# Two-layer graph attention network over windows of 125 target nodes

A Trainium2 kernel in Tile, and a series of changes to it. Each change is traced through the code, then its result is given.

Nodes are handled in windows of 125 targets, and each window's edges fill `CAP` blocks of 128 slots, taken four blocks at a time as the entries of `GROUPS`. In `fast_l0` GpSimd gathers key and value rows into `kvp`, ScalarE widens one-hots into `ot`, TensorE expands queries into `qe`, Vector forms scores and weighted values, and TensorE sums them per target into `acc`. `prologue` and `node_phase` are generators in a first-in first-out `Background`, advanced one step by each `tick` and forced by `finish`. The framework places all semaphores, a tile waits at its first write for a free slot of its tag, and `tc.manual_schedule()` leaves each engine its instructions in written order. A second layer does the same with a softmax, and a general path exists beside the fast one.

## The inputs

The reference program's inputs, by name, type and shape:

~~~text
x: float32 [3125, 256]
src: int32 [103125]
dst: int32 [103125]
L0_gnn_Wq: float32 [256, 256]
L0_gnn_bq: float32 [256]
L0_gnn_Wk: float32 [256, 256]
L0_gnn_bk: float32 [256]
L0_gnn_Wv: float32 [256, 256]
L0_gnn_bv: float32 [256]
L0_gnn_Wp: float32 [256, 256]
L0_gnn_bp: float32 [256]
L0_gnn_ln_g: float32 [256]
L0_gnn_ln_b: float32 [256]
L0_gnn_W1: float32 [1024, 256]
L0_gnn_b1: float32 [1024]
L0_gnn_W2: float32 [256, 1024]
L0_gnn_b2: float32 [256]
L1_gnn_W_s: float32 [256, 256]
L1_gnn_W_t: float32 [256, 256]
L1_gnn_W_attn: float32 [1, 256]
L1_gnn_W_fc: float32 [256, 256]
L1_gnn_b_fc: float32 [256]
~~~

## The kernel

This version passes the check below. Parts that the changes do not touch are left out, as marked.

~~~python
import math
from contextlib import ExitStack
import concourse.bass as bass
import concourse.tile as tile
from concourse import mybir
from concourse.bass import ds
from concourse._compat import with_exitstack
F32 = mybir.dt.float32
F32R = mybir.dt.float32r
BF16 = mybir.dt.bfloat16
I32 = mybir.dt.int32
AF = mybir.ActivationFunctionType
OP = mybir.AluOpType
AX = mybir.AxisListType
PSUM = bass.MemoryType.PSUM
DRAM = bass.MemoryType.DRAM
EXP_LN = "natural_log_exp_and_others"
P = 128
NB = 125
H = 8
HD = 32
EPS = 1e-5
CLIP = 10.0
DEN_LO = 1e-25
DEN_HI = 1e30
EMAX = 75.0
def col(ap1d):
    return ap1d.rearrange("(p o) -> p o", o=1)
@with_exitstack
def tile_gnn(ctx: ExitStack, tc: tile.TileContext, x, src, dst,
# ... lines 31 to 33 left out
    N, C = x.shape
    E = src.shape[0]
    FF = W1.shape[0]
    NW = N // NB
    EB = E // NB
    SL = CAP * P
    NS = NW * CAP
    NHI = -(-N // P)
    H3 = 3 * NHI
    KC = C // P
    FC = FF // P
    TW = C + 2
    SW = 2 * C + 2
    QS = 1.0 / math.sqrt(HD)
    SCLIP = CLIP * math.sqrt(HD)
    assert NW * NB == N and EB * NB == E and KC == 2 and CAP % 2 == 0 and SL <= E
    const = ctx.enter_context(tc.tile_pool(name="const", bufs=1))
    dram = ctx.enter_context(tc.tile_pool(name="dram", bufs=1, space=DRAM))
    ctx.enter_context(tc.manual_schedule())
    kv_d = dram.tile([N, 2 * C], F32, name="kv_d")
    drow_d = dram.tile([NW, SL], BF16, name="drow_d")
    lrow_d = dram.tile([NW, SL], BF16, name="lrow_d")
    tab_d = dram.tile([N, SW], F32, name="tab_d")
    t_d = dram.tile([N, 2 * TW], F32, name="t_d")
    xe_d = dram.tile([NW, P, CAP, C], F32, name="xe_d")
    ident = const.tile([P, P], F32, name="ident")
    jp = const.tile([P, P], I32, name="jp")
    nc.gpsimd.iota(jp, pattern=[[1, P]], base=0, channel_multiplier=-1)
    nc.vector.tensor_scalar(ident, jp, 0.0, None, op0=OP.is_equal)
    iota_f = const.tile([P, P], F32, name="iota_f")
    nc.gpsimd.iota(iota_f, pattern=[[1, P]], base=0, channel_multiplier=0,
                   allow_small_or_imprecise_dtypes=True)
    iota_b = const.tile([P, P], BF16, name="iota_b")
    nc.vector.tensor_copy(iota_b, iota_f)
    iota_p = const.tile([P, 1], F32, name="iota_p")
    nc.gpsimd.iota(iota_p, pattern=[[0, 1]], base=0, channel_multiplier=1,
                   allow_small_or_imprecise_dtypes=True)
    iota_n = const.tile([P, 1], F32, name="iota_n")
    nc.vector.tensor_scalar(iota_n, iota_p, -1.0, 1.0, op0=OP.mult, op1=OP.add)
    wbase = const.tile([P, NW], F32, name="wbase")
    nc.gpsimd.iota(wbase, pattern=[[NB, NW]], base=0, channel_multiplier=0,
                   allow_small_or_imprecise_dtypes=True)
    ones_c = const.tile([P, 1], F32, name="ones_c")
    nc.vector.memset(ones_c, 1.0)
    ones_r = const.tile([2, P], F32, name="ones_r")
    nc.vector.tensor_scalar(ones_r.bitcast(F32R), iota_f[:2], 0.0, None, op0=OP.is_ge)
    eps_c = const.tile([P, 1], F32, name="eps_c")
    nc.vector.memset(eps_c, EPS)
    c15 = const.tile([P, 1], F32, name="c15")
    nc.vector.memset(c15, 1.5)
    identb = const.tile([P, P], BF16, name="identb")
    nc.vector.tensor_copy(identb, ident)
    WkvT = const.tile([P, KC, 2 * C], F32, name="WkvT")
    WqT = const.tile([P, KC, C], F32, name="WqT")
    WpT = const.tile([P, KC, C], F32, name="WpT")
    W1T = const.tile([P, KC, FF], F32, name="W1T")
    W2T = const.tile([P, FC, C], F32, name="W2T")
    WsT = const.tile([P, KC, C], F32, name="WsT")
    WtT = const.tile([P, KC, TW], F32, name="WtT")
    WfcT = const.tile([P, KC, C], F32, name="WfcT")
    brow = const.tile([2, 4, C], F32, name="brow")
    b1p = const.tile([P, FC], F32, name="b1p")
    wat = const.tile([P, C], F32, name="wat")
    srcI = const.tile([P, NS], I32, name="srcI")
    rel = const.tile([P, NS], F32, name="rel")
    inw = const.tile([P, NS], F32, name="inw")
    flags = const.tile([1, 4], F32, name="flags")
    nc.vector.memset(flags, 0.0)
    def transpose_weight(wn, rows, dst_of, ps_pool, pool):
        R = rows // P
        cols = wn.shape[2]
        for k in range(cols // P):
            for r0 in range(0, R, 4):
                n = min(4, R - r0)
                ps = ps_pool.tile([P, 4, P], F32, name="wtp", bufs=2)
                for r in range(n):
                    nc.tensor.transpose(ps[:, r, :], wn[:, r0 + r, k * P:(k + 1) * P], ident)
                nc.scalar.activation(dst_of(k, r0 * P, n * P),
                                     ps[:, :n, :].rearrange("p r c -> p (r c)"), AF.Copy)
    with tc.tile_pool(name="su", bufs=2) as su, tc.tile_pool(name="sups", bufs=2, space=PSUM) as sups:
        def load_w(W, name):
            rows, cols = W.shape
            t = su.tile([P, rows // P, cols], F32, name=name, bufs=1)
            nc.sync.dma_start(t, W.rearrange("(r p) c -> p r c", p=P))
            return t
        dstI = su.tile([NB, EB], I32, name="dstI", bufs=1)
        nc.sync.dma_start(dstI, dst.rearrange("(p e) -> p e", p=NB))
        wk_n = load_w(Wk, "wk_n")
        wv_n = load_w(Wv, "wv_n")
        xin = su.tile([NB, NW, C], F32, name="xin", bufs=1)
        xv = x.rearrange("(w p) c -> p w c", p=NB)
        w0 = 0
        while w0 < NW:
            w1 = min(NW, w0 + 5)
            nc.sync.dma_start(xin[:, w0:w1, :], xv[:, w0:w1, :])
            w0 = w1
        bkv = su.tile([NB, 2, C], F32, name="bkv", bufs=1)
        nc.scalar.dma_start(bkv[:, 0, :], bk.partition_broadcast(NB))
        nc.scalar.dma_start(bkv[:, 1, :], bv.partition_broadcast(NB))
        bro = su.tile([2, 2, 4, C], F32, name="bro", bufs=1)
        for i, b in enumerate((bq, bp, b2, b_fc)):
            nc.scalar.dma_start(bro[:, 0, i, :], b.partition_broadcast(2))
        nc.scalar.dma_start(wat, W_attn[0].partition_broadcast(P))
        nc.vector.tensor_copy(bro[:, 1].bitcast(F32R), bro[:, 0])
        nc.vector.scalar_tensor_tensor(bro[:, 0], bro[:, 1], -1.0, bro[:, 0], op0=OP.mult, op1=OP.add)
        nc.vector.tensor_scalar(bro[:, 0], bro[:, 0], iota_p[:2], None, op0=OP.mult)
        nc.vector.tensor_scalar(bro[:, 1], bro[:, 1], iota_n[:2], None, op0=OP.mult)
        nc.vector.tensor_tensor(brow.bitcast(F32R), bro[:, 0], bro[:, 1], op=OP.add)
        transpose_weight(wk_n, C, lambda k, l, n: WkvT[:, k, l:l + n], sups, su)
        transpose_weight(wv_n, C, lambda k, l, n: WkvT[:, k, C + l:C + l + n], sups, su)
        dstF = su.tile([NB, EB], F32, name="dstF", bufs=1)
        nc.vector.tensor_copy(dstF, dstI)
        cnt = su.tile([NB, NW], F32, name="cnt", bufs=1)
        nc.vector.memset(cnt, 0.0)
        scr = su.tile([NB, EB], F32, name="scr", bufs=1)
        for w in range(1, NW):
            nc.vector.tensor_scalar(scr, dstF, float(NB * w), 0.0, op0=OP.is_lt, op1=OP.add,
                                    accum_out=cnt[:, w:w + 1])
        pso = sups.tile([1, NW], F32, name="misc", bufs=1)
        nc.tensor.matmul(pso, ones_c[:NB], cnt, start=True, stop=True)
        offI = su.tile([1, NW], I32, name="offI", bufs=1)
        nc.vector.tensor_scalar(offI, pso, float(E - SL), None, op0=OP.min)
        WG = 5
        for g0 in range(0, NW, WG):
            g1 = min(NW, g0 + WG)
            n = g1 - g0
            si = su.tile([CAP, WG, P], I32, name="si")
            di = su.tile([CAP, WG, P], I32, name="di")
# ... lines 162 to 165 left out
            sf = su.tile([CAP, WG, P], F32, name="sf")
            df = su.tile([CAP, WG, P], F32, name="df")
            nc.vector.tensor_copy(sf[:, :n], si[:, :n])
            nc.vector.tensor_tensor(df[:, :n], di[:, :n],
                                    wbase[:CAP, g0:g1, None].to_broadcast([CAP, n, P]), op=OP.subtract)
            nc.vector.tensor_scalar(df[:, :n], df[:, :n], -1.0, float(NB + 1), op0=OP.max, op1=OP.min)
            db = su.tile([CAP, WG, P], BF16, name="db")
            nc.vector.tensor_copy(db[:, :n], df[:, :n])
            nc.sync.dma_start(drow_d[g0:g1].rearrange("w (j p) -> j w p", p=P), db[:, :n])
            lI = su.tile([CAP, WG, P], I32, name="lI")
            nc.vector.tensor_scalar(lI[:, :n], si[:, :n], P - 1, None, op0=OP.bitwise_and)
            lb = su.tile([CAP, WG, P], BF16, name="lb")
            nc.vector.tensor_copy(lb[:, :n], lI[:, :n])
            nc.sync.dma_start(lrow_d[g0:g1].rearrange("w (j p) -> j w p", p=P), lb[:, :n])
            ps = sups.tile([P, 2, WG * CAP], F32, name="idxp", bufs=1)
# ... lines 181 to 186 left out
        for w in range(NW):
            if w % 2 == 0:
                m = min(2, NW - w)
                psx = sups.tile([P, 2, KC, NB], F32, name="psx")
                for i in range(m):
# ... lines 192 to 194 left out
                xT = su.tile([P, 2, KC, NB], F32, name="xT")
                nc.scalar.activation(xT[:, :m], psx[:, :m], AF.Copy)
            ps = sups.tile([NB, 2 * C], F32, name="pskv")
            for k in range(KC):
                nc.tensor.matmul(ps, xT[:, w % 2, k, :], WkvT[:, k, :], start=(k == 0), stop=(k == KC - 1))
            kvt = su.tile([NB, 2 * C], F32, name="kvt", bufs=3)
            nc.vector.tensor_tensor(kvt, ps, bkv.rearrange("p a c -> p (a c)"), op=OP.add)
# ... lines 202 to 204 left out
        cov = su.tile([P, 1], F32, name="cov", bufs=1)
        nc.vector.tensor_reduce(cov, inw, AX.X, OP.add)
        psc = sups.tile([1, 1], F32, name="misc", bufs=1)
# ... lines 208 to 215 left out
        wn = su.tile([P, KC, FF], F32, name="w2_n", bufs=1)
# ... lines 217 to 222 left out
        wn = load_w(W_fc, "wf_n")
        transpose_weight(wn, C, lambda k, l, n: WfcT[:, k, l:l + n], sups, su)
        cols = su.tile([P, KC, 3], F32, name="cols", bufs=1)
        nc.scalar.dma_start(cols[:, :, 0], ln_g.rearrange("(k p) -> p k", p=P))
        nc.scalar.dma_start(cols[:, :, 1], ln_b.rearrange("(k p) -> p k", p=P))
        nc.scalar.dma_start(cols[:, :, 2], W_attn[0].rearrange("(k p) -> p k", p=P))
        b1c = su.tile([P, FC], F32, name="b1c", bufs=1)
        nc.scalar.dma_start(b1c, b1.rearrange("(f p) -> p f", p=P))
        psb = sups.tile([P, FC], F32, name="misc", bufs=1)
# ... lines 232 to 236 left out
        for k in range(KC):
            nc.vector.tensor_scalar(W1T[:, k, :], W1T[:, k, :], cols[:, k, 0:1], None, op0=OP.mult)
        psu = sups.tile([P, KC], F32, name="misc", bufs=1)
        for k in range(KC):
# ... lines 241 to 243 left out
        nc.vector.memset(WtT[:, :, C:], 0.0)
        nc.vector.tensor_scalar(WtT[:, :, C], psu, 0.2, None, op0=OP.mult)
    def copy_act(o, i):
        nc.scalar.activation(o, i, AF.Copy)
    def layer_norm(pool, xin_, o):
        st = pool.tile([NB, 6], F32, name="lst")
        nc.vector.bn_stats(st, xin_)
        mv = pool.tile([NB, 2], F32, name="lmv")
        nc.vector.bn_aggr(mv, st)
        yield
        r = pool.tile([NB, 6], F32, name="lrr")
        v, r0 = r[:, 0:1], r[:, 1:2]
        nc.scalar.activation(v, mv[:, 1:2], AF.Identity, bias=eps_c[:NB])
        nc.scalar.activation(r[:, 2:3], v, AF.Ln)
        nc.scalar.activation(r0, r[:, 2:3], AF.Exp, scale=-0.5)
        nc.scalar.activation(r[:, 3:4], r0, AF.Copy, scale=v)
        nc.scalar.activation(r[:, 4:5], r[:, 3:4], AF.Copy, scale=r0)
        nc.scalar.activation(r[:, 4:5], r[:, 4:5], AF.Identity, scale=-0.5, bias=c15[:NB])
        nc.scalar.activation(r[:, 5:6], r[:, 4:5], AF.Copy, scale=r0)
        yield
        nc.vector.tensor_scalar(o, xin_, mv[:, 0:1], r[:, 5:6], op0=OP.subtract, op1=OP.mult)
        yield
    def transpose_rows(pool, pp, xin_, name):
        ps = pp.tile([P, KC, NB], F32, name="np", bufs=2)
        for k in range(KC):
            nc.tensor.transpose(ps[:, k, :], xin_[:, k * P:(k + 1) * P], ident[:NB, :NB])
        t = pool.tile([P, KC, NB], F32, name=name)
        copy_act(t, ps)
        return t
    def biased(pp, i):
        np_ = pp.tile([P, C], F32, name="np", bufs=2)
        nc.tensor.matmul(np_, ones_r.bitcast(F32R), brow[:, i, :].bitcast(F32R), start=True, stop=False)
        return np_[:NB]
    def make_q(pool, pp, xw):
        xT = transpose_rows(pool, pp, xw, "qxT")
        yield None
        ps = biased(pp, 0)
        for k in range(KC):
            nc.tensor.matmul(ps, xT[:, k, :], WqT[:, k, :], start=False, stop=(k == KC - 1))
        q2 = pool.tile([NB, 2, C], F32, name="q2")
        nc.scalar.activation(q2[:, 0, :].bitcast(F32R), ps, AF.Copy)
        nc.vector.tensor_tensor(q2[:, 1, :].bitcast(F32R), ps, q2[:, 0, :], op=OP.subtract)
        yield q2
    def expand(ps, ohT, q2):
        nc.tensor.matmul(ps, ohT.bitcast(F32R), q2[:, 0, :].bitcast(F32R), start=True, stop=False)
        nc.tensor.matmul(ps, ohT.bitcast(F32R), q2[:, 1, :].bitcast(F32R), start=False, stop=True)
    def node_phase(pool, pp, acc, xw, tab_dst, t_dst):
        rd = pool.tile([NB, H], F32, name="rd")
        nc.vector.tensor_scalar(rd, acc[:, C:], 1e-6, None, op0=OP.max)
        nc.vector.reciprocal(rd, rd)
        wvn = pool.tile([NB, C], F32, name="wvn")
        nc.vector.tensor_tensor(wvn.rearrange("p (h d) -> p h d", h=H),
                                acc[:, :C].rearrange("p (h d) -> p h d", h=H),
                                rd[:, :, None].to_broadcast([NB, H, HD]), op=OP.mult)
        yield
        wT = transpose_rows(pool, pp, wvn, "nT")
        yield
        ps = biased(pp, 1)
        for k in range(KC):
            nc.tensor.matmul(ps, wT[:, k, :], WpT[:, k, :], start=False, stop=(k == KC - 1))
        xr = pool.tile([NB, C], F32, name="xr")
        nc.vector.tensor_tensor(xr, ps, xw, op=OP.add)
        yield
        xh = pool.tile([NB, C], F32, name="xh")
# ... lines 308 to 311 left out
        g = pool.tile([P, FC, NB], F32, name="gel")
        pss = []
        for f0 in range(0, FC, 4):
            ps = pp.tile([P, 4, P], F32, name="np", bufs=2)
# ... lines 316 to 322 left out
        for f in range(FC):
            nc.scalar.activation(g[:, f, :], pss[f // 4][:, f % 4, :NB], AF.Gelu, bias=b1p[:, f:f + 1])
        nc.scalar.preload_act_table_set(EXP_LN)
        yield
        ps = biased(pp, 2)
        for f in range(FC):
            nc.tensor.matmul(ps, g[:, f, :], W2T[:, f, :], start=False, stop=(f == FC - 1))
            if f % 2:
                yield
        nc.vector.tensor_tensor(xr, ps, xr, op=OP.add)
        row = pool.tile([NB, SW], F32, name="row")
# ... lines 334 to 336 left out
        pss = pp.tile([NB, C], F32, name="np", bufs=2)
# ... lines 338 to 340 left out
        pst = pp.tile([NB, TW], F32, name="np", bufs=2)
# ... lines 342 to 344 left out
        th = pool.tile([NB, 2, TW], F32, name="th")
        nc.scalar.activation(th[:, 0, :].bitcast(F32R), pst, AF.Copy)
        yield
        nc.vector.tensor_tensor(pss, pst[:, :C], row[:, :C], op=OP.add)
        nc.vector.tensor_tensor(th[:, 1, :].bitcast(F32R), pst, th[:, 0, :], op=OP.subtract)
        sl = pool.tile([NB, 1], F32, name="sl")
        nc.vector.scalar_tensor_tensor(wvn, pss, 0.0, wat[:NB], op0=OP.max, op1=OP.mult, accum_out=sl)
        nc.vector.scalar_tensor_tensor(row[:, C:C + 1], sl, -0.8, pst[:, C:C + 1],
                                       op0=OP.mult, op1=OP.subtract)
        nc.vector.memset(row[:, C + 1:C + 2], 0.0)
        nc.sync.dma_start(tab_dst, row)
        nc.sync.dma_start(t_dst, th.rearrange("p a c -> p (a c)"))
        yield
    def final_phase(pool, pp, agg, x1, out_dst):
        ag = pool.tile([NB, C], F32, name="ag")
        copy_act(ag, agg)
        yield
        aT = transpose_rows(pool, pp, ag, "aT")
        yield
        ps = biased(pp, 3)
        for k in range(KC):
            nc.tensor.matmul(ps, aT[:, k, :], WfcT[:, k, :], start=False, stop=(k == KC - 1))
        y = pool.tile([NB, C], F32, name="y")
        nc.vector.tensor_tensor(y, ps, x1, op=OP.add)
        o = pool.tile([NB, C], F32, name="o")
# ... lines 370 to 372 left out
    def run_all(gen):
        r = None
        for v in gen:
            r = v
        return r
    def gather(o, table, idx):
        nc.gpsimd.indirect_dma_start(out=o, out_offset=None, in_=table,
                                     in_offset=bass.IndirectOffsetOnAxis(ap=idx, axis=0))
# ... lines 381 to 384 left out
    PR = CAP // 2
    class Background:
        def __init__(self):
            self.gens = []
        def add(self, gen):
            self.gens.append(gen)
            return gen
        def tick(self):
            if self.gens and next(self.gens[0], self) is self:
                self.gens.pop(0)
        def finish(self, gen):
            while gen in self.gens:
                self.tick()
        def drain(self):
            while self.gens:
                self.tick()
    GB = 4
    GROUPS = [(w, b, min(GB, CAP - b)) for w in range(NW) for b in range(0, CAP, GB)]
    GPW = -(-CAP // GB)
    def target_onehot(pool, w, o):
        rb = pool.tile([NB, SL], BF16, name="rb", bufs=1)
        nc.sync.dma_start(rb, drow_d[w].partition_broadcast(NB))
        yield
        nc.vector.tensor_scalar(o, rb, iota_p[:NB], None, op0=OP.is_equal)
        yield
    def fast_l0():
        with tc.tile_pool(name="l0", bufs=2) as pool, \
                tc.tile_pool(name="l0n", bufs=2) as npool, \
                tc.tile_pool(name="l0p", bufs=2, space=PSUM) as pp:
            Q, DT, XW, KVP, WVT, OT, OH, ACC, SC, ST = {}, {}, {}, {}, {}, {}, {}, {}, {}, {}
            NG = len(GROUPS)
            bg = Background()
            def prologue(w):
                XW[w] = npool.tile([NB, C], F32, name="xw", bufs=3)
                nc.sync.dma_start(XW[w], x_w[w])
                DT[w] = pool.tile([NB, SL], BF16, name="dt")
                yield from target_onehot(pool, w, DT[w])
                for v in make_q(npool, pp, XW[w]):
                    Q[w] = v
                    yield
            def issue_gather(i):
                w, b0, n = GROUPS[i]
                KVP[i] = pool.tile([P, GB, 2 * C], F32, name="kvp", bufs=6)
                for a in range(n):
                    c = w * CAP + b0 + a
                    gather(KVP[i][:, a, :], kv_d[:, :], srcI[:, c:c + 1])
            def onehot_t(i):
                w, b0, n = GROUPS[i]
                OT[i] = pool.tile([NB, GB * P], F32, name="ot", bufs=4)
                nc.scalar.activation(OT[i][:, :n * P].bitcast(F32R), DT[w][:, b0 * P:(b0 + n) * P], AF.Copy)
            def score_mm(i):
                w, b0, n = GROUPS[i]
                SC[i] = pp.tile([P, GB, C], F32, name="qe")
                for a in range(n):
                    expand(SC[i][:, a, :], OT[i][:, a * P:(a + 1) * P], Q[w])
            def onehot(i):
                w, b0, n = GROUPS[i]
                ps = pp.tile([P, GB, P], BF16, name="tp", bufs=1)
                for a in range(n):
                    nc.tensor.transpose(ps[:, a, :NB], DT[w][:, (b0 + a) * P:(b0 + a + 1) * P], identb[:NB, :NB])
                OH[i] = pool.tile([P, GB, P], F32, name="oh", bufs=2)
                copy_act(OH[i][:, :n, :NB], ps[:, :n, :NB])
            def products(i):
                n = GROUPS[i][2]
                ST[i] = pool.tile([P, GB, C], F32, name="pr")
                nc.vector.tensor_tensor(ST[i][:, :n], SC[i][:, :n], KVP[i][:, :n, :C], op=OP.mult)
            def head_sums(i):
                n = GROUPS[i][2]
                s = pool.tile([P, GB, H], F32, name="s", bufs=3)
                nc.vector.tensor_reduce(s[:, :n], ST[i][:, :n].rearrange("p a (h d) -> p a h d", h=H), AX.X, OP.add)
                ST[i] = s
            def exps(i):
                n = GROUPS[i][2]
                s = ST[i]
                nc.vector.tensor_scalar(s[:, :n], s[:, :n], SCLIP, -SCLIP, op0=OP.min, op1=OP.max)
                WVT[i] = pool.tile([P, GB, C + H], F32, name="wv", bufs=5)
                nc.scalar.activation(WVT[i][:, :n, C:], s[:, :n], AF.Exp, scale=QS)
            def weigh(i):
                n = GROUPS[i][2]
                wv = WVT[i]
                nc.vector.tensor_tensor(
                    wv[:, :n, :C].rearrange("p a (h d) -> p a h d", h=H),
                    KVP[i][:, :n, C:].rearrange("p a (h d) -> p a h d", h=H),
                    wv[:, :n, C:, None].to_broadcast([P, n, H, HD]), op=OP.mult)
            def segsum(i, lo, hi):
                w, b0, n = GROUPS[i]
                if b0 == 0 and lo == 0:
                    ACC[w] = pp.tile([NB, C + H], F32, name="acc", bufs=1)
                for a in range(lo, min(hi, n)):
                    nc.tensor.matmul(ACC[w], OH[i][:, a, :NB], WVT[i][:, a, :],
                                     start=(b0 + a == 0), stop=(b0 + a == CAP - 1))
                if lo < n <= hi and b0 + n == CAP:
                    g = node_phase(npool, pp, ACC[w], XW[w], tab_w[w], t_w[w])
                    next(g)
                    bg.add(g)
            nc.scalar.preload_act_table_set(EXP_LN)
            PRO = {0: bg.add(prologue(0))}
            bg.finish(PRO[0])
            AH = 3
            for i in range(min(AH, NG)):
                issue_gather(i)
            for i in range(3):
                onehot_t(i)
            score_mm(0)
            for i in range(NG + 3):
                live = i < NG
                w, b0, n = GROUPS[min(i, NG - 1)]
                if live and b0 == 3 * GB and w + 1 < NW:
                    PRO[w + 1] = bg.add(prologue(w + 1))
                if i + 3 < NG:
                    w2 = GROUPS[i + 3][0]
                    if w2 != w:
                        bg.finish(PRO[w2])
                    onehot_t(i + 3)
                if i + 1 < NG:
                    score_mm(i + 1)
                if live:
                    products(i)
                bg.tick()
                if i >= 3:
                    segsum(i - 3, 0, 2)
                if live:
                    head_sums(i)
                bg.tick()
                if i >= 3:
                    segsum(i - 3, 2, GB)
                if 2 <= i < NG + 2:
                    onehot(i - 2)
                    weigh(i - 2)
                if i + AH < NG:
                    issue_gather(i + AH)
                bg.tick()
                if live:
                    exps(i)
                bg.tick()
            bg.drain()
    wE = const.tile([P, NS], F32, name="wE")
    hib = const.tile([P, NHI * 0 + NS], BF16, name="hib")
    lof = const.tile([P, NS], F32, name="lof")
    rd3 = const.tile([P, 3, NHI], BF16, name="rd3")
    def split3(pool, o, v, tmp, shape):
        nc.vector.tensor_copy(o[0], v)
        nc.vector.tensor_tensor(tmp, v, o[0], op=OP.subtract)
        nc.vector.tensor_copy(o[1], tmp)
        nc.vector.tensor_tensor(tmp, tmp, o[1], op=OP.subtract)
        nc.vector.tensor_copy(o[2], tmp)
    def hi_onehot(pool, w):
        oh = pool.tile([P, CAP, NHI], BF16, name="ohh")
        nc.vector.tensor_tensor(oh, hib[:, w * CAP:(w + 1) * CAP, None].to_broadcast([P, CAP, NHI]),
                                iota_b[:, None, :NHI].to_broadcast([P, CAP, NHI]), op=OP.is_equal)
        return oh
    def fast_l1a():
        with tc.tile_pool(name="la", bufs=2) as pool, \
                tc.tile_pool(name="lap", bufs=2, space=PSUM) as pp, \
                tc.tile_pool(name="lad", bufs=1, space=PSUM) as pd:
            hI = pool.tile([P, NS], I32, name="hI", bufs=1)
# ... lines 541 to 544 left out
            den = pd.tile([P, H3], F32, name="den")
            NP_ = NW * PR
            SR, OT, TH, R, E2 = {}, {}, {}, {}, {}
            def prologue(w):
                TH[w] = pool.tile([NB, 2, TW], F32, name="th")
                nc.sync.dma_start(TH[w].rearrange("p a c -> p (a c)"), t_w[w])
                rb = pool.tile([NB, SL], BF16, name="rb", bufs=1)
                nc.sync.dma_start(rb, drow_d[w].partition_broadcast(NB))
                R[w] = pool.tile([P, CAP], F32, name="R")
                E2[w] = pool.tile([P, CAP], F32, name="E2")
                yield
                ot = pool.tile([NB, SL], F32, name="ot")
                OT[w] = ot
                n = 4
                st = SL // n
                for i in range(n):
                    nc.vector.tensor_scalar(ot[:, i * st:(i + 1) * st].bitcast(F32R),
                                            rb[:, i * st:(i + 1) * st], iota_p[:NB], None,
                                            op0=OP.is_equal)
                    yield
            def issue_gather(i):
                SR[i] = pool.tile([P, 2, SW], F32, name="sr", bufs=6)
                w, j = divmod(i, PR)
                for a in range(2):
                    b = w * CAP + 2 * j + a
                    gather(SR[i][:, a, :], tab_d[:, :], srcI[:, b:b + 1])
            def block(i):
# ... lines 572 to 574 left out
                ps = pp.tile([P, 2, 512], F32, name="z")
                for a in range(2):
                    b = 2 * j + a
                    oh = OT[w][:, b * P:(b + 1) * P].bitcast(F32R)
                    nc.tensor.matmul(ps[:, a, :TW], oh, TH[w][:, 0, :].bitcast(F32R), start=True, stop=False)
                    nc.tensor.matmul(ps[:, a, :TW], oh, TH[w][:, 1, :].bitcast(F32R), start=False, stop=False)
                    nc.tensor.matmul(ps[:, a, :TW], ident, sr[:, a, :TW], start=False, stop=True)
                for a in range(2):
                    junk = pool.tile([P, C], BF16, name="junk")
# ... lines 584 to 586 left out
            def window_end(w):
                s = slice(w * CAP, (w + 1) * CAP)
                e = pool.tile([P, CAP], F32, name="e")
                nc.vector.scalar_tensor_tensor(e, R[w], 0.8, E2[w], op0=OP.mult, op1=OP.add)
                nc.vector.tensor_scalar(e, e, EMAX, None, op0=OP.min)
                ex = pool.tile([P, CAP], F32, name="ex")
# ... lines 593 to 596 left out
                w3 = pool.tile([P, CAP, 3], BF16, name="w3")
                split3(pool, [w3[:, :, k] for k in range(3)], wE[:, s], ex, None)
                yield
                r3 = pool.tile([P, CAP, 3, NHI], BF16, name="r3")
# ... lines 601 to 604 left out
                for b in range(CAP):
                    lo = pool.tile([P, P], BF16, name="lo", bufs=3)
# ... lines 607 to 614 left out
            AH = 4
# ... lines 616 to 635 left out
            d1 = pool.tile([P, NHI], F32, name="d1", bufs=1)
# ... lines 637 to 639 left out
            nid = pool.tile([P, NHI], F32, name="nid", bufs=1)
# ... lines 641 to 644 left out
            ok = pool.tile([P, 2, NHI], F32, name="ok", bufs=1)
            nc.vector.tensor_scalar(ok[:, 0], d1, DEN_LO, None, op0=OP.is_ge)
            nc.vector.tensor_scalar(ok[:, 1], d1, DEN_HI, None, op0=OP.is_le)
            okc = pool.tile([P, 1], F32, name="okc", bufs=1)
            nc.vector.tensor_reduce(okc, ok.rearrange("p a c -> p (a c)"), AX.X, OP.add)
            pso = pd.tile([1, 1], F32, name="pso")
# ... lines 651 to 653 left out
            rdn = pool.tile([P, NHI], F32, name="rdn", bufs=1)
            nc.vector.reciprocal(rdn, d1)
            split3(pool, [rd3[:, k, :] for k in range(3)], rdn, d1, None)
    def fast_l1b():
        G = 6
        with tc.tile_pool(name="lb", bufs=2) as pool, \
                tc.tile_pool(name="lbp", bufs=2, space=PSUM) as pp:
            AL, X1 = {}, {}
            def prologue(w):
                X1[w] = pool.tile([NB, C], F32, name="x1", bufs=3)
                nc.sync.dma_start(X1[w], tab_w[w][:, TW:])
                rb = pool.tile([P, SL], BF16, name="rb")
                nc.sync.dma_start(rb, lrow_d[w].partition_broadcast(P))
                oh = hi_onehot(pool, w)
                yield
                ot = pool.tile([P, SL], BF16, name="ot")
                nc.vector.tensor_scalar(ot, rb, iota_p, None, op0=OP.is_equal)
                yield
                rE = pool.tile([P, CAP], F32, name="rE")
                for b0 in range(0, CAP, G):
                    n = min(G, CAP - b0)
                    ps = pp.tile([P, G, 3, NHI], F32, name="rp")
                    for b in range(n):
                        nc.tensor.matmul(ps[:, b].rearrange("p a c -> p (a c)"), ot[:, (b0 + b) * P:(b0 + b + 1) * P],
                                         rd3.rearrange("p a c -> p (a c)"), start=True, stop=True)
                    m = pool.tile([P, G, 3, NHI], F32, name="m")
                    nc.vector.tensor_tensor(m[:, :n], ps[:, :n],
                                            oh[:, b0:b0 + n, None, :].to_broadcast([P, n, 3, NHI]),
                                            op=OP.mult)
                    nc.vector.tensor_reduce(rE[:, b0:b0 + n], m[:, :n].rearrange("p b a c -> p b (a c)"), AX.X, OP.add)
                    yield
                AL[w] = pool.tile([P, CAP], F32, name="al")
                nc.vector.tensor_tensor(AL[w], rE, wE[:, w * CAP:(w + 1) * CAP], op=OP.mult)
                yield
            BL = 4
            bg = []
            run_all(prologue(0))
            for w in range(NW):
                if w + 1 < NW:
                    bg.append(prologue(w + 1))
                acc = pp.tile([NB, C], F32, name="acc")
                for b0 in range(0, CAP, BL):
                    n = min(BL, CAP - b0)
                    xe = pool.tile([P, BL, C], F32, name="xe", bufs=4)
                    nc.sync.dma_start(xe[:, :n, :], xe_d[w][:, b0:b0 + n, :])
                    for b in range(b0, b0 + n):
                        A = pool.tile([P, P], F32, name="A", bufs=4)
# ... lines 701 to 714 left out
    def general():
        e_d = dram.tile([E], F32, name="e_d")
        m_d = dram.tile([N, 2], F32, name="m_d")
        def advance(wb):
            nc.vector.tensor_scalar(wb, wb, float(NB), None, op0=OP.add)
        def edge_ids(pool, j):
            ids = pool.tile([NB, 2], I32, name="ids")
            nc.sync.dma_start(ids[:, 0:1], col(src[ds(j * NB, NB)]))
            nc.sync.dma_start(ids[:, 1:2], col(dst[ds(j * NB, NB)]))
            return ids
        def one_hot(pool, oh, ids, wb):
            rl = pool.tile([NB, 1], F32, name="rl")
            nc.vector.tensor_tensor(rl, ids, wb, op=OP.subtract)
            nc.vector.tensor_scalar(oh, iota_f[:NB, :NB], rl, None, op0=OP.is_equal)
            return rl
        with tc.tile_pool(name="g0", bufs=1) as pool, tc.tile_pool(name="g0p", bufs=1, space=PSUM) as pp:
            wb = pool.tile([NB, 1], F32, name="wb")
            nc.vector.memset(wb, 0.0)
            oh = pool.tile([P, NB], F32, name="oh")
            nc.vector.memset(oh, 0.0)
            with tc.For_i(0, NW, 1) as w:
                xw = pool.tile([NB, C], F32, name="xw")
                nc.sync.dma_start(xw, x[ds(w * NB, NB), :])
                q2 = run_all(make_q(pool, pp, xw))
                acc = pool.tile([NB, C + H], F32, name="acc")
                nc.vector.memset(acc, 0.0)
                with tc.For_i(0, EB, 1) as j:
                    ids = edge_ids(pool, j)
                    kvp = pool.tile([NB, 2 * C], F32, name="kvp")
                    gather(kvp, kv_d[:, :], ids[:, 0:1])
                    one_hot(pool, oh[:NB], ids[:, 1:2], wb)
                    pt = pp.tile([NB, P], F32, name="pt")
                    nc.tensor.transpose(pt, oh, ident)
                    ohT = pool.tile([NB, P], F32, name="ohT")
                    nc.scalar.activation(ohT.bitcast(F32R), pt, AF.Copy)
                    pq = pp.tile([P, C], F32, name="pq")
                    expand(pq, ohT, q2)
                    pr = pool.tile([NB, C], F32, name="pr")
                    nc.vector.tensor_tensor(pr, pq[:NB], kvp[:, :C], op=OP.mult)
                    s = pool.tile([NB, H], F32, name="s")
                    nc.vector.tensor_reduce(s, pr.rearrange("p (h d) -> p h d", h=H), AX.X, OP.add)
                    nc.vector.tensor_scalar(s, s, SCLIP, -SCLIP, op0=OP.min, op1=OP.max)
                    wv = pool.tile([NB, C + H], F32, name="wv")
# ... lines 758 to 761 left out
                    pa = pp.tile([NB, C + H], F32, name="pa")
# ... lines 763 to 766 left out
        with tc.tile_pool(name="g1", bufs=1) as pool, tc.tile_pool(name="g1p", bufs=1, space=PSUM) as pp:
            with tc.For_i(0, EB, 1) as j:
                ids = edge_ids(pool, j)
                sr = pool.tile([NB, SW], F32, name="sr")
                gather(sr, tab_d[:, :], ids[:, 0:1])
                tg = pool.tile([NB, 2 * TW], F32, name="tg")
                gather(tg, t_d[:, :], ids[:, 1:2])
                z = pool.tile([NB, TW], F32, name="z")
                nc.vector.tensor_tensor(z, tg[:, :TW], tg[:, TW:], op=OP.add)
                nc.vector.tensor_tensor(z, z, sr[:, :TW], op=OP.add)
                junk = pool.tile([NB, C], F32, name="junk")
                r = pool.tile([NB, 1], F32, name="r")
                nc.vector.scalar_tensor_tensor(junk, z[:, :C], 0.0, wat[:NB], op0=OP.max, op1=OP.mult,
                                               accum_out=r)
                e = pool.tile([NB, 1], F32, name="e")
                nc.vector.scalar_tensor_tensor(e, r, 0.8, z[:, C:C + 1], op0=OP.mult, op1=OP.add)
                nc.sync.dma_start(col(e_d[ds(j * NB, NB)]), e)
            wb = pool.tile([NB, 1], F32, name="wb")
            nc.vector.memset(wb, 0.0)
            oh = pool.tile([NB, NB], F32, name="oh")
            rm = pool.tile([NB, NB], F32, name="rm")
            den = pool.tile([NB, 1], F32, name="den")
            mrow = pool.tile([NB, NB], F32, name="mrow")
            def edge_scores(j):
                ids = edge_ids(pool, j)
                e = pool.tile([NB, 1], F32, name="e")
                nc.sync.dma_start(e, col(e_d[ds(j * NB, NB)]))
                return ids, e
            with tc.For_i(0, NW, 1) as w:
                nc.vector.memset(rm, -3e38)
                with tc.For_i(0, EB, 1) as j:
                    ids, e = edge_scores(j)
                    one_hot(pool, oh, ids[:, 0:1], wb)
                    u = pool.tile([NB, NB], F32, name="u")
# ... lines 801 to 803 left out
                pt = pp.tile([NB, NB], F32, name="pt")
                nc.tensor.transpose(pt, rm, ident[:NB, :NB])
                md = pool.tile([NB, 2], F32, name="md")
                nc.vector.tensor_reduce(md[:, 0:1], pt, AX.X, OP.max)
                pm = pp.tile([NB, NB], F32, name="pm")
# ... lines 809 to 811 left out
                with tc.For_i(0, EB, 1) as j:
                    ids, e = edge_scores(j)
                    one_hot(pool, oh, ids[:, 0:1], wb)
                    u = pool.tile([NB, NB], F32, name="u")
                    me = pool.tile([NB, 1], F32, name="me")
                    nc.vector.scalar_tensor_tensor(u, oh, 1.0, mrow, op0=OP.mult, op1=OP.mult, accum_out=me)
                    nc.vector.tensor_scalar(e, e, me, 0.0, op0=OP.subtract, op1=OP.min)
                    ex = pool.tile([NB, 1], F32, name="ex")
                    nc.scalar.activation(ex, e, AF.Exp)
                    pd = pp.tile([NB, 1], F32, name="pd")
# ... lines 822 to 827 left out
            wb = pool.tile([NB, 1], F32, name="wb2")
            nc.vector.memset(wb, 0.0)
            acc = pool.tile([NB, C], F32, name="acc")
            with tc.For_i(0, NW, 1) as w:
                nc.vector.memset(acc, 0.0)
                x1 = pool.tile([NB, C], F32, name="x1")
                nc.sync.dma_start(x1, tab_d[ds(w * NB, NB), TW:])
                with tc.For_i(0, EB, 1) as j:
                    ids, e = edge_scores(j)
                    sr = pool.tile([NB, SW], F32, name="sr")
                    gather(sr, tab_d[:, :], ids[:, 0:1])
                    mg = pool.tile([NB, 2], F32, name="mg")
                    gather(mg, m_d[:, :], ids[:, 0:1])
                    al = pool.tile([NB, 1], F32, name="al")
# ... lines 842 to 845 left out
                    A = pool.tile([NB, NB], F32, name="A")
                    nc.vector.tensor_scalar(A, oh, al, None, op0=OP.mult)
                    pa = pp.tile([NB, C], F32, name="pa")
# ... lines 849 to 855 left out
    bad = const.tile([1, 2], I32, name="bad")
# ... lines 857 to 860 left out
_INS = ['x', 'src', 'dst', 'L0_gnn_Wq', 'L0_gnn_bq', 'L0_gnn_Wk', 'L0_gnn_bk', 'L0_gnn_Wv', 'L0_gnn_bv',
        'L0_gnn_Wp', 'L0_gnn_bp', 'L0_gnn_ln_g', 'L0_gnn_ln_b', 'L0_gnn_W1', 'L0_gnn_b1', 'L0_gnn_W2',
        'L0_gnn_b2', 'L1_gnn_W_s', 'L1_gnn_W_t', 'L1_gnn_W_attn', 'L1_gnn_W_fc', 'L1_gnn_b_fc']
def kernel(**inputs):
# ... lines 865 to 869 left out
    for name in _INS:
        a = _np.ascontiguousarray(inputs[name])
        arrays[f"in_{name}"] = a
        args.append(nc.dram_tensor(f"in_{name}", a.shape, mybir.dt.from_np(a.dtype), kind="ExternalInput").ap())
    shape = arrays["in_x"].shape
    args.append(nc.dram_tensor("out_0", shape, F32, kind="ExternalOutput").ap())
# ... lines 876 to 880 left out
~~~

## The check

Each version is built for the chip and then run in the instruction-level simulator with its race detector on. The run must end, and the outputs must be finite and agree with the reference within bounds. A version can fail by a data race (a PSUM bank conflict among them), a semaphore race, a deadlock, NaN or inf, wrong values, a read of memory that it has not written, or a refusal by the build. The simulator fills memory that was never written with NaN and refuses most reads of bytes that still belong to an earlier tile. Tile gives a tile its slot at its first write; tiles of one tag take their slots in the order in which the code first writes them, while other ready work may be reordered; a deadlock over slots is found when the kernel is built.

## Change 1, to the kernel above

~~~diff
--- before.py
+++ after.py
@@ -277,9 +277,10 @@
     def make_q(pool, pp, xw):
         xT = transpose_rows(pool, pp, xw, "qxT")
         yield None
-        ps = biased(pp, 0)
+        ps = pp.tile([NB, C], F32, name="np", bufs=2)
         for k in range(KC):
-            nc.tensor.matmul(ps, xT[:, k, :], WqT[:, k, :], start=False, stop=(k == KC - 1))
+            nc.tensor.matmul(ps, xT[:, k, :], WqT[:, k, :], start=(k == 0), stop=False)
+        nc.tensor.matmul(ps, ones_r[:, :NB], brow[:, 0, :], start=False, stop=True)
         q2 = pool.tile([NB, 2, C], F32, name="q2")
         nc.scalar.activation(q2[:, 0, :].bitcast(F32R), ps, AF.Copy)
         nc.vector.tensor_tensor(q2[:, 1, :].bitcast(F32R), ps, q2[:, 0, :], op=OP.subtract)
@@ -298,9 +299,10 @@
         yield
         wT = transpose_rows(pool, pp, wvn, "nT")
         yield
-        ps = biased(pp, 1)
+        ps = pp.tile([NB, C], F32, name="np", bufs=2)
         for k in range(KC):
-            nc.tensor.matmul(ps, wT[:, k, :], WpT[:, k, :], start=False, stop=(k == KC - 1))
+            nc.tensor.matmul(ps, wT[:, k, :], WpT[:, k, :], start=(k == 0), stop=False)
+        nc.tensor.matmul(ps, ones_r[:, :NB], brow[:, 1, :], start=False, stop=True)
         xr = pool.tile([NB, C], F32, name="xr")
         nc.vector.tensor_tensor(xr, ps, xw, op=OP.add)
         yield
~~~

The change makes `make_q` and the `WpT` accumulation of `node_phase` start with the weight matmuls and add the bias last through an fp32 matmul of `ones_r` and `brow`, replacing `biased` there. Two things are to be checked: whether the `k == 0` matmul starts each group in a `np` tile that nothing else still uses, and whether both partitions of `ones_r` and `brow` together yield the unsplit bias.

Each new `ps` is a `np` tile first written by the `k == 0` matmul with `start=True`. It gets its slot only when an earlier holder's last reader is done. `Background.tick` advances only the head generator, and the `next(g)` in `segsum` stops at the first yield, before any `np` tile, so one generator at a time uses the two slots. A PSUM slot is padded to a whole bank, and the Trainium skill's page "PSUM — Partial Sum Buffer" says a starting matmul clears written-bits only in its own bank. The `k == 1` matmul and the bias matmul then add over the same [NB, C] area, with no yield inside either group.

`bro[:, 1]` is the F32R-rounded bias and `bro[:, 0]` the bias minus it. Multiplying them by (1, 0) and (0, 1) leaves the rounded bias in row 0 of `brow` and the residue in row 1. `ones_r[:, :NB]` has 1.0 in both rows, so contraction over two partitions gives their sum, the bias. `brow[:, 0, :]` comes from `bq` and `brow[:, 1, :]` from `bp`, as each caller needs.

Verdict: it passes the check.

Result: the version passed the check.

## Change 2, on top of change 1

~~~diff
--- before.py
+++ after.py
@@ -68,15 +68,13 @@
     iota_p = const.tile([P, 1], F32, name="iota_p")
     nc.gpsimd.iota(iota_p, pattern=[[0, 1]], base=0, channel_multiplier=1,
                    allow_small_or_imprecise_dtypes=True)
-    iota_n = const.tile([P, 1], F32, name="iota_n")
-    nc.vector.tensor_scalar(iota_n, iota_p, -1.0, 1.0, op0=OP.mult, op1=OP.add)
     wbase = const.tile([P, NW], F32, name="wbase")
     nc.gpsimd.iota(wbase, pattern=[[NB, NW]], base=0, channel_multiplier=0,
                    allow_small_or_imprecise_dtypes=True)
     ones_c = const.tile([P, 1], F32, name="ones_c")
     nc.vector.memset(ones_c, 1.0)
-    ones_r = const.tile([2, P], F32, name="ones_r")
-    nc.vector.tensor_scalar(ones_r.bitcast(F32R), iota_f[:2], 0.0, None, op0=OP.is_ge)
+    ones_r = const.tile([1, P], F32, name="ones_r")
+    nc.vector.memset(ones_r, 1.0)
     eps_c = const.tile([P, 1], F32, name="eps_c")
     nc.vector.memset(eps_c, EPS)
     c15 = const.tile([P, 1], F32, name="c15")
@@ -91,7 +89,7 @@
     WsT = const.tile([P, KC, C], F32, name="WsT")
     WtT = const.tile([P, KC, TW], F32, name="WtT")
     WfcT = const.tile([P, KC, C], F32, name="WfcT")
-    brow = const.tile([2, 4, C], F32, name="brow")
+    brow = const.tile([1, 4, C], F32, name="brow")
     b1p = const.tile([P, FC], F32, name="b1p")
     wat = const.tile([P, C], F32, name="wat")
     srcI = const.tile([P, NS], I32, name="srcI")
@@ -130,15 +128,9 @@
         bkv = su.tile([NB, 2, C], F32, name="bkv", bufs=1)
         nc.scalar.dma_start(bkv[:, 0, :], bk.partition_broadcast(NB))
         nc.scalar.dma_start(bkv[:, 1, :], bv.partition_broadcast(NB))
-        bro = su.tile([2, 2, 4, C], F32, name="bro", bufs=1)
         for i, b in enumerate((bq, bp, b2, b_fc)):
-            nc.scalar.dma_start(bro[:, 0, i, :], b.partition_broadcast(2))
+            nc.scalar.dma_start(brow[:, i, :], b.rearrange("(o c) -> o c", o=1))
         nc.scalar.dma_start(wat, W_attn[0].partition_broadcast(P))
-        nc.vector.tensor_copy(bro[:, 1].bitcast(F32R), bro[:, 0])
-        nc.vector.scalar_tensor_tensor(bro[:, 0], bro[:, 1], -1.0, bro[:, 0], op0=OP.mult, op1=OP.add)
-        nc.vector.tensor_scalar(bro[:, 0], bro[:, 0], iota_p[:2], None, op0=OP.mult)
-        nc.vector.tensor_scalar(bro[:, 1], bro[:, 1], iota_n[:2], None, op0=OP.mult)
-        nc.vector.tensor_tensor(brow.bitcast(F32R), bro[:, 0], bro[:, 1], op=OP.add)
         transpose_weight(wk_n, C, lambda k, l, n: WkvT[:, k, l:l + n], sups, su)
         transpose_weight(wv_n, C, lambda k, l, n: WkvT[:, k, C + l:C + l + n], sups, su)
         dstF = su.tile([NB, EB], F32, name="dstF", bufs=1)
@@ -270,10 +262,6 @@
         t = pool.tile([P, KC, NB], F32, name=name)
         copy_act(t, ps)
         return t
-    def biased(pp, i):
-        np_ = pp.tile([P, C], F32, name="np", bufs=2)
-        nc.tensor.matmul(np_, ones_r.bitcast(F32R), brow[:, i, :].bitcast(F32R), start=True, stop=False)
-        return np_[:NB]
     def make_q(pool, pp, xw):
         xT = transpose_rows(pool, pp, xw, "qxT")
         yield None
@@ -326,7 +314,8 @@
             nc.scalar.activation(g[:, f, :], pss[f // 4][:, f % 4, :NB], AF.Gelu, bias=b1p[:, f:f + 1])
         nc.scalar.preload_act_table_set(EXP_LN)
         yield
-        ps = biased(pp, 2)
+        ps = pp.tile([NB, C], F32, name="np", bufs=2)
+        nc.tensor.matmul(ps, ones_r[:, :NB], brow[:, 2, :], start=True, stop=False)
         for f in range(FC):
             nc.tensor.matmul(ps, g[:, f, :], W2T[:, f, :], start=False, stop=(f == FC - 1))
             if f % 2:
@@ -363,9 +352,10 @@
         yield
         aT = transpose_rows(pool, pp, ag, "aT")
         yield
-        ps = biased(pp, 3)
+        ps = pp.tile([NB, C], F32, name="np", bufs=2)
         for k in range(KC):
-            nc.tensor.matmul(ps, aT[:, k, :], WfcT[:, k, :], start=False, stop=(k == KC - 1))
+            nc.tensor.matmul(ps, aT[:, k, :], WfcT[:, k, :], start=(k == 0), stop=False)
+        nc.tensor.matmul(ps, ones_r[:, :NB], brow[:, 3, :], start=False, stop=True)
         y = pool.tile([NB, C], F32, name="y")
         nc.vector.tensor_tensor(y, ps, x1, op=OP.add)
         o = pool.tile([NB, C], F32, name="o")
@@ -426,13 +416,13 @@
                     yield
             def issue_gather(i):
                 w, b0, n = GROUPS[i]
-                KVP[i] = pool.tile([P, GB, 2 * C], F32, name="kvp", bufs=6)
+                KVP[i] = pool.tile([P, GB, 2 * C], F32, name="kvp", bufs=4)
                 for a in range(n):
                     c = w * CAP + b0 + a
                     gather(KVP[i][:, a, :], kv_d[:, :], srcI[:, c:c + 1])
             def onehot_t(i):
                 w, b0, n = GROUPS[i]
-                OT[i] = pool.tile([NB, GB * P], F32, name="ot", bufs=4)
+                OT[i] = pool.tile([NB, GB * P], F32, name="ot", bufs=3)
                 nc.scalar.activation(OT[i][:, :n * P].bitcast(F32R), DT[w][:, b0 * P:(b0 + n) * P], AF.Copy)
             def score_mm(i):
                 w, b0, n = GROUPS[i]
@@ -444,7 +434,7 @@
                 ps = pp.tile([P, GB, P], BF16, name="tp", bufs=1)
                 for a in range(n):
                     nc.tensor.transpose(ps[:, a, :NB], DT[w][:, (b0 + a) * P:(b0 + a + 1) * P], identb[:NB, :NB])
-                OH[i] = pool.tile([P, GB, P], F32, name="oh", bufs=2)
+                OH[i] = pool.tile([P, GB, P], F32, name="oh", bufs=4)
                 copy_act(OH[i][:, :n, :NB], ps[:, :n, :NB])
             def products(i):
                 n = GROUPS[i][2]
@@ -459,7 +449,7 @@
                 n = GROUPS[i][2]
                 s = ST[i]
                 nc.vector.tensor_scalar(s[:, :n], s[:, :n], SCLIP, -SCLIP, op0=OP.min, op1=OP.max)
-                WVT[i] = pool.tile([P, GB, C + H], F32, name="wv", bufs=5)
+                WVT[i] = pool.tile([P, GB, C + H], F32, name="wv", bufs=3)
                 nc.scalar.activation(WVT[i][:, :n, C:], s[:, :n], AF.Exp, scale=QS)
             def weigh(i):
                 n = GROUPS[i][2]
~~~

The change loads biases into a one-row `brow` by DMA, removes `biased` and the F32R split, and resizes `kvp`, `ot`, `oh` and `wv`. Two things are to be checked: whether every remaining use of `ones_r` and `brow` agrees with the one-row fp32 form, and whether the smaller `kvp`, `ot` and `wv` counts cover each tile from first write to last read without a circular wait.

`ones_r` is now [1, P] set to 1.0, and `brow` is [1, 4, C], filled by four DMAs in the order `bq, bp, b2, b_fc`. The printed uses are `brow[:, 0, :]` in `make_q`, `brow[:, 1, :]` and `brow[:, 2, :]` in `node_phase`, and `brow[:, 3, :]` in `final_phase`. Each pairs [1, C] with `ones_r[:, :NB]`, both plain fp32, so a one-partition contraction adds the bias once. For index 2 the bias matmul starts the group, and every later one has `start=False`.

In iteration i gather i + 3 needs the slot of `KVP[i - 1]`, freed by `weigh(i - 1)` in iteration i + 1. Vector work ahead of that needs gathers up to i + 1 only, which are already issued.

`onehot_t(i + 3)` needs `OT[i]`, last read by `score_mm(i)` in iteration i − 1. `exps(i)` needs `WVT[i - 3]`, last read by `segsum(i - 3, 2, GB)` earlier in iteration i, after `weigh(i - 3)` in iteration i − 1. No wait points at work that depends on the waiter.

Verdict: it passes the check.

Result: the version passed the check.

## Change 3, on top of change 2

~~~diff
--- before.py
+++ after.py
@@ -401,7 +401,7 @@
         yield
     def fast_l0():
         with tc.tile_pool(name="l0", bufs=2) as pool, \
-                tc.tile_pool(name="l0n", bufs=2) as npool, \
+                tc.tile_pool(name="l0n", bufs=3) as npool, \
                 tc.tile_pool(name="l0p", bufs=2, space=PSUM) as pp:
             Q, DT, XW, KVP, WVT, OT, OH, ACC, SC, ST = {}, {}, {}, {}, {}, {}, {}, {}, {}, {}
             NG = len(GROUPS)
@@ -475,39 +475,41 @@
             AH = 3
             for i in range(min(AH, NG)):
                 issue_gather(i)
-            for i in range(3):
-                onehot_t(i)
+            onehot_t(0)
+            onehot_t(1)
             score_mm(0)
-            for i in range(NG + 3):
+            onehot(0)
+            for i in range(NG + 2):
+                w, b0, n = GROUPS[min(i, NG - 1)]
                 live = i < NG
-                w, b0, n = GROUPS[min(i, NG - 1)]
-                if live and b0 == 3 * GB and w + 1 < NW:
+                if live and b0 == 0 and w + 1 < NW:
                     PRO[w + 1] = bg.add(prologue(w + 1))
-                if i + 3 < NG:
-                    w2 = GROUPS[i + 3][0]
+                if i + 2 < NG:
+                    w2 = GROUPS[i + 2][0]
                     if w2 != w:
                         bg.finish(PRO[w2])
-                    onehot_t(i + 3)
+                    onehot_t(i + 2)
+                if live:
+                    products(i)
+                if i >= 2:
+                    segsum(i - 2, 0, 2)
+                bg.tick()
+                if live:
+                    head_sums(i)
+                if i >= 2:
+                    segsum(i - 2, 2, GB)
+                bg.tick()
+                if 1 <= i <= NG:
+                    weigh(i - 1)
+                if i + AH < NG:
+                    issue_gather(i + AH)
                 if i + 1 < NG:
                     score_mm(i + 1)
-                if live:
-                    products(i)
-                bg.tick()
-                if i >= 3:
-                    segsum(i - 3, 0, 2)
-                if live:
-                    head_sums(i)
-                bg.tick()
-                if i >= 3:
-                    segsum(i - 3, 2, GB)
-                if 2 <= i < NG + 2:
-                    onehot(i - 2)
-                    weigh(i - 2)
-                if i + AH < NG:
-                    issue_gather(i + AH)
                 bg.tick()
                 if live:
                     exps(i)
+                if i + 1 < NG:
+                    onehot(i + 1)
                 bg.tick()
             bg.drain()
     wE = const.tile([P, NS], F32, name="wE")
~~~

The change shortens the `fast_l0` pipeline by one step, moves `onehot`, `score_mm` and the ticks, queues `prologue` at a window's first group, and gives `npool` three buffers. Two things are to be checked: whether all reads of `DT[w - 1]` are issued before `DT[w + 1]` claims its slot, and whether `weigh(i - 1)` frees the `kvp` slot that `issue_gather(i + AH)` needs.

Let i0 be the first group of window w. `PRO[w + 1]` is queued in iteration i0, so its second step, the Vector write of `DT[w + 1]`, comes no earlier than the second tick there. The last group of window w − 1 is i0 − 1. Its `onehot_t(i0 - 1)` stands in iteration i0 − 3 and its `onehot(i0 - 1)` in iteration i0 − 2. On TensorE the latter follows `segsum(i0 - 4, ...)`, whose `weigh(i0 - 4)` stands in iteration i0 − 3. Every read of `DT[w - 1]` thus depends only on Vector work ahead of the write, and two `dt` slots suffice.

Gather i + 3 in iteration i needs the slot of `KVP[i - 1]` among four. `products(i - 1)` read it in iteration i − 1, and `weigh(i - 1)` stands directly above `issue_gather(i + AH)`. That `weigh` needs `exps(i - 1)` from iteration i − 1. `exps(i)` in turn reuses the `wv` slot of `WVT[i - 3]`, whose `segsum` stands in iteration i − 1. The slot is freed by earlier work.

Verdict: it passes the check.

Result: the version passed the check.

## Change 4, on top of change 2

~~~diff
--- before.py
+++ after.py
@@ -423,7 +423,8 @@
             def onehot_t(i):
                 w, b0, n = GROUPS[i]
                 OT[i] = pool.tile([NB, GB * P], F32, name="ot", bufs=3)
-                nc.scalar.activation(OT[i][:, :n * P].bitcast(F32R), DT[w][:, b0 * P:(b0 + n) * P], AF.Copy)
+                nc.scalar.activation(OT[i][:, :n * P].bitcast(F32R), DT[w][:, b0 * P:(b0 + n) * P], AF.Relu,
+                                     scale=-1.0, bias=ones_c[:NB])
             def score_mm(i):
                 w, b0, n = GROUPS[i]
                 SC[i] = pp.tile([P, GB, C], F32, name="qe")
@@ -475,39 +476,41 @@
             AH = 3
             for i in range(min(AH, NG)):
                 issue_gather(i)
-            for i in range(3):
-                onehot_t(i)
+            onehot_t(0)
+            onehot_t(1)
             score_mm(0)
-            for i in range(NG + 3):
+            onehot(0)
+            for i in range(NG + 2):
+                w, b0, n = GROUPS[min(i, NG - 1)]
                 live = i < NG
-                w, b0, n = GROUPS[min(i, NG - 1)]
-                if live and b0 == 3 * GB and w + 1 < NW:
+                if live and b0 == 0 and w + 1 < NW:
                     PRO[w + 1] = bg.add(prologue(w + 1))
-                if i + 3 < NG:
-                    w2 = GROUPS[i + 3][0]
+                if i + 2 < NG:
+                    w2 = GROUPS[i + 2][0]
                     if w2 != w:
                         bg.finish(PRO[w2])
-                    onehot_t(i + 3)
+                    onehot_t(i + 2)
+                if live:
+                    products(i)
+                if i >= 2:
+                    segsum(i - 2, 0, 2)
+                bg.tick()
+                if live:
+                    head_sums(i)
+                if i >= 2:
+                    segsum(i - 2, 2, GB)
+                bg.tick()
+                if 1 <= i <= NG:
+                    weigh(i - 1)
+                if i + AH < NG:
+                    issue_gather(i + AH)
                 if i + 1 < NG:
                     score_mm(i + 1)
-                if live:
-                    products(i)
-                bg.tick()
-                if i >= 3:
-                    segsum(i - 3, 0, 2)
-                if live:
-                    head_sums(i)
-                bg.tick()
-                if i >= 3:
-                    segsum(i - 3, 2, GB)
-                if 2 <= i < NG + 2:
-                    onehot(i - 2)
-                    weigh(i - 2)
-                if i + AH < NG:
-                    issue_gather(i + AH)
                 bg.tick()
                 if live:
                     exps(i)
+                if i + 1 < NG:
+                    onehot(i + 1)
                 bg.tick()
             bg.drain()
     wE = const.tile([P, NS], F32, name="wE")
~~~

The change shortens and reorders the `fast_l0` pipeline and makes `onehot_t` compute `AF.Relu` with scale -1.0 and bias `ones_c` in place of `AF.Copy`. Two things are to be checked: whether all reads of `DT[w - 1]` are issued before `DT[w + 1]` claims its slot, and whether `OT[i]` is one exactly at each edge's target row, given what `target_onehot` stores in `DT`.

Let i0 be the first group of window w. `PRO[w + 1]` is queued in iteration i0, and its `DT[w + 1]` write comes no earlier than the second tick there. The last reads of `DT[w - 1]` are `onehot_t(i0 - 1)` in iteration i0 − 3 and `onehot(i0 - 1)` in iteration i0 − 2. Both stand before that write, so the two `dt` slots hold.

`target_onehot` stores `rb == iota_p`, which is 1.0 where the partition is the edge's target row and 0.0 elsewhere. `onehot_t` now computes relu(−1.0 · DT + 1.0). At the target row this is relu(0) = 0, and at each of the other 124 rows it is relu(1) = 1. `OT[i]` is therefore the complement of the one-hot.

`expand` then gives each edge of the window the sum of the queries of the 124 other nodes in the window instead of its target's query. `products`, `head_sums` and `exps` build attention weights from that sum. The clip to ±`SCLIP` keeps the exponentials finite, and `onehot` still reads `DT` correctly, so finite but wrong weights are summed at the right node. The outputs have wrong values.

Verdict: it gives wrong values.

Result: the version gave wrong values.

~~~text
output 0 (3125, 256): relative error 1.801e-01 (under 2e-2 is asked for); farthest at (2938, 115): 1.1645708084106445 for 0.14390064775943756
~~~

## Change 5, on top of change 2

~~~diff
--- before.py
+++ after.py
@@ -475,39 +475,43 @@
             AH = 3
             for i in range(min(AH, NG)):
                 issue_gather(i)
-            for i in range(3):
-                onehot_t(i)
+            onehot_t(0)
+            onehot_t(1)
             score_mm(0)
-            for i in range(NG + 3):
+            onehot(0)
+            for i in range(NG + 2):
+                w, b0, n = GROUPS[min(i, NG - 1)]
                 live = i < NG
-                w, b0, n = GROUPS[min(i, NG - 1)]
-                if live and b0 == 3 * GB and w + 1 < NW:
+                if live and b0 == 0 and w + 1 < NW:
                     PRO[w + 1] = bg.add(prologue(w + 1))
-                if i + 3 < NG:
-                    w2 = GROUPS[i + 3][0]
+                if i + AH < NG:
+                    issue_gather(i + AH)
+                if i + 2 < NG:
+                    w2 = GROUPS[i + 2][0]
                     if w2 != w:
                         bg.finish(PRO[w2])
-                    onehot_t(i + 3)
+                    onehot_t(i + 2)
+                if live:
+                    products(i)
+                if i >= 2:
+                    segsum(i - 2, 0, 2)
+                bg.tick()
+                if live:
+                    head_sums(i)
+                if i >= 2:
+                    segsum(i - 2, 2, GB)
+                bg.tick()
+                if 1 <= i <= NG:
+                    weigh(i - 1)
+                if i + AH < NG:
+                    issue_gather(i + AH)
                 if i + 1 < NG:
                     score_mm(i + 1)
-                if live:
-                    products(i)
-                bg.tick()
-                if i >= 3:
-                    segsum(i - 3, 0, 2)
-                if live:
-                    head_sums(i)
-                bg.tick()
-                if i >= 3:
-                    segsum(i - 3, 2, GB)
-                if 2 <= i < NG + 2:
-                    onehot(i - 2)
-                    weigh(i - 2)
-                if i + AH < NG:
-                    issue_gather(i + AH)
                 bg.tick()
                 if live:
                     exps(i)
+                if i + 1 < NG:
+                    onehot(i + 1)
                 bg.tick()
             bg.drain()
     wE = const.tile([P, NS], F32, name="wE")
~~~

The change shortens and reorders the `fast_l0` pipeline and calls `issue_gather(i + AH)` at two points of each iteration. Two things are to be checked: whether four `kvp` slots admit both tiles allocated per group without a wait on work that itself needs those gathers, and whether `products` and `weigh` of a group both read the same fully gathered `KVP[i]` tile.

Group j = i + 3 gets two tiles in iteration i, and no line reads the first. At the top of iteration i the live tiles are `KVP` of groups i − 1 to i + 2, which fill four slots. The first new tile waits for `KVP[i - 1]`, freed by `weigh(i - 1)` in the same iteration. Ahead of that on Vector is `products(i)`, whose gathers were issued by iteration i − 3, so the GpSimd queue waits on work that needs no later gather. The unread tile has only its gather writes, so its slot frees when they land. The second tile takes it beside groups i, i + 1 and i + 2, four again.

Both assignments to `KVP[j]` happen in iteration j − 3, and the second stays. `products(j)` in iteration j and `weigh(j)` in iteration j + 1 look it up afterwards, so both read that one tile, ordered after its gathers. Groups 0 to 2 are assigned once, before the loop.

`onehot(i + 1)` finishes a window's `DT` reads two iterations before the next first group, so the `dt` slots hold too.

Verdict: it passes the check.

Result: the version passed the check.
